# Moving the high halves of the hi/lo float32r splits from GpSimd to VectorE and ScalarE, in the attention and expert phases

A Trainium2 kernel in raw Bass, reviewed for correctness before it was run.

## The reference

~~~python
import numpy as np
import jax
import jax.numpy as jnp
def _softmax(x, axis=-1):
    return jax.nn.softmax(x, axis=axis)
def _gelu(x):
    return jax.nn.gelu(x, approximate=True)
def _silu(x):
    return jax.nn.silu(x)
def _sigmoid(x):
    return jax.nn.sigmoid(x)
def _layernorm(x, axis=-1, eps=1e-05):
    m = jnp.mean(x, axis=axis, keepdims=True)
    v = jnp.var(x, axis=axis, keepdims=True)
    return (x - m) / jnp.sqrt(v + eps)
def _scatter_add(tgt, idx, src, axis=0):
    return tgt.at[idx].add(src)
def _segment_sum(src, seg, n):
    return jax.ops.segment_sum(src, seg, n)
kernel_name = 'mk_seq_postln_d1_jaxref_r8_536120'
def setup_inputs(seed: int=0):
    np.random.seed(seed)
    _w = jnp.asarray
    def _L0_attn_setup():
        import jax, jax.numpy as jnp
        import numpy as np
        D_HEAD = 128
        ROTARY_BASE = 1250
        INF_APPROX = 1e+30
        def _rope(x):
            B, T, H, D = x.shape
            pos = jnp.arange(T, dtype=jnp.float32)
            dims = jnp.arange(D // 2, dtype=jnp.float32)
            ang_freqs = jnp.power(float(ROTARY_BASE), -dims / (D // 2))
            radians = pos[:, None] * ang_freqs[None, :]
            cos = jnp.cos(radians)[None, :, None, :].astype(x.dtype)
            sin = jnp.sin(radians)[None, :, None, :].astype(x.dtype)
            even, odd = jnp.split(x, 2, axis=-1)
            return jnp.concatenate([even * cos - odd * sin, even * sin + odd * cos], axis=-1)
        key = jax.random.key(seed)
        kx, kq, kk, kv, ko = jax.random.split(key, 5)
        B, T, M, H, D = (2, 256, 256, 16, 128)
        n_layer = 24
        x = jax.random.normal(kx, (B, T, M), dtype=jnp.float32)
        w_aq = jax.random.normal(kq, (H, M, D), dtype=jnp.float32) * M ** (-0.5)
        w_ak = jax.random.normal(kk, (H, M, D), dtype=jnp.float32) * M ** (-0.5)
        w_av = jax.random.normal(kv, (H, M, D), dtype=jnp.float32) * M ** (-0.5)
        w_ao = jax.random.normal(ko, (H, D, M), dtype=jnp.float32) * (2 * M * n_layer) ** (-0.5)
        return {'x': x, 'w_aq': w_aq, 'w_ak': w_ak, 'w_av': w_av, 'w_ao': w_ao}
    _L0_attn_in = _L0_attn_setup()
    def _L0_ffn_setup():
        import jax, jax.numpy as jnp
        import numpy as np
        DIM = 256
        EXPERT_DIM = 128
        N_EXPERTS = 16
        TOPK = 2
        N_SHARED = 1
        B, T = (4, 256)
        key = jax.random.key(seed)
        ks = jax.random.split(key, 9)
        s = 0.02
        return {'x': jax.random.normal(ks[0], (B, T, DIM), jnp.float32), 'router_w': jax.random.normal(ks[1], (N_EXPERTS, DIM), jnp.float32) * s, 'router_bias': jnp.zeros((N_EXPERTS,), jnp.float32), 'Wu': jax.random.normal(ks[2], (N_EXPERTS, DIM, EXPERT_DIM), jnp.float32) * s, 'Wg': jax.random.normal(ks[3], (N_EXPERTS, DIM, EXPERT_DIM), jnp.float32) * s, 'Wd': jax.random.normal(ks[4], (N_EXPERTS, EXPERT_DIM, DIM), jnp.float32) * s, 'Su': jax.random.normal(ks[5], (N_SHARED, DIM, EXPERT_DIM * TOPK), jnp.float32) * s, 'Sg': jax.random.normal(ks[6], (N_SHARED, DIM, EXPERT_DIM * TOPK), jnp.float32) * s, 'Sd': jax.random.normal(ks[7], (N_SHARED, EXPERT_DIM * TOPK, DIM), jnp.float32) * s}
    _L0_ffn_in = _L0_ffn_setup()
    _d = {'L0_attn_x': _L0_attn_in['x'], 'L0_attn_w_aq': _L0_attn_in['w_aq'], 'L0_attn_w_ak': _L0_attn_in['w_ak'], 'L0_attn_w_av': _L0_attn_in['w_av'], 'L0_attn_w_ao': _L0_attn_in['w_ao'], 'L0_ffn_router_w': _L0_ffn_in['router_w'], 'L0_ffn_router_bias': _L0_ffn_in['router_bias'], 'L0_ffn_Wu': _L0_ffn_in['Wu'], 'L0_ffn_Wg': _L0_ffn_in['Wg'], 'L0_ffn_Wd': _L0_ffn_in['Wd'], 'L0_ffn_Su': _L0_ffn_in['Su'], 'L0_ffn_Sg': _L0_ffn_in['Sg'], 'L0_ffn_Sd': _L0_ffn_in['Sd']}
    _x0 = _d['L0_attn_x']
    _d['L0_attn_x'] = jax.random.normal(jax.random.fold_in(jax.random.key(seed), 1), (1, 1024, 256), dtype=_x0.dtype)
    del _x0
    return _d
def reference(L0_attn_x, L0_attn_w_aq, L0_attn_w_ak, L0_attn_w_av, L0_attn_w_ao, L0_ffn_router_w, L0_ffn_router_bias, L0_ffn_Wu, L0_ffn_Wg, L0_ffn_Wd, L0_ffn_Su, L0_ffn_Sg, L0_ffn_Sd):
    def _L0_attn_ref(x, w_aq, w_ak, w_av, w_ao):
        import jax, jax.numpy as jnp
        import numpy as np
        D_HEAD = 128
        ROTARY_BASE = 1250
        INF_APPROX = 1e+30
        def _rope(x):
            B, T, H, D = x.shape
            pos = jnp.arange(T, dtype=jnp.float32)
            dims = jnp.arange(D // 2, dtype=jnp.float32)
            ang_freqs = jnp.power(float(ROTARY_BASE), -dims / (D // 2))
            radians = pos[:, None] * ang_freqs[None, :]
            cos = jnp.cos(radians)[None, :, None, :].astype(x.dtype)
            sin = jnp.sin(radians)[None, :, None, :].astype(x.dtype)
            even, odd = jnp.split(x, 2, axis=-1)
            return jnp.concatenate([even * cos - odd * sin, even * sin + odd * cos], axis=-1)
        q = jnp.einsum('btm,hmd->bthd', x, w_aq)
        k = jnp.einsum('btm,hmd->bthd', x, w_ak)
        v = jnp.einsum('btm,hmd->bthd', x, w_av)
        q = _rope(q)
        k = _rope(k)
        s = jnp.einsum('bihd,bjhd->bhij', q, k) / D_HEAD
        T = x.shape[1]
        i = jnp.arange(T)[:, None]
        j = jnp.arange(T)[None, :]
        mask = (i < j).astype(s.dtype)[None, None, :, :]
        s = s - INF_APPROX * mask
        p = jax.nn.softmax(s, axis=-1)
        o = jnp.einsum('bhij,bjhd->bihd', p, v)
        r = jnp.einsum('bihd,hdm->bim', o, w_ao)
        return r
    def _L0_ffn_ref(x, router_w, router_bias, Wu, Wg, Wd, Su, Sg, Sd):
        import jax, jax.numpy as jnp
        import numpy as np
        DIM = 256
        EXPERT_DIM = 128
        N_EXPERTS = 16
        TOPK = 2
        N_SHARED = 1
        B, T = (4, 256)
        Bx, Tx, D = x.shape
        flat = x.reshape(Bx * Tx, D)
        logits = flat @ router_w.T
        scores = jax.nn.softmax(logits, axis=-1)
        _, topk_idx = jax.lax.top_k(logits + router_bias, TOPK)
        topk_scores = jnp.take_along_axis(scores, topk_idx, axis=-1)
        topk_scores = topk_scores / topk_scores.sum(-1, keepdims=True)
        combine = jnp.einsum('nk,nke->ne', topk_scores, jax.nn.one_hot(topk_idx, N_EXPERTS, dtype=scores.dtype))
        out = jnp.zeros_like(flat)
        for e in range(N_EXPERTS):
            h = jax.nn.silu(flat @ Wu[e]) * (flat @ Wg[e])
            out = out + combine[:, e:e + 1] * (h @ Wd[e])
        for s in range(N_SHARED):
            out = out + jax.nn.silu(flat @ Su[s]) * (flat @ Sg[s]) @ Sd[s]
        return out.reshape(Bx, Tx, D)
    x = L0_attn_x
    x = _layernorm(x + _L0_attn_ref(x, L0_attn_w_aq, L0_attn_w_ak, L0_attn_w_av, L0_attn_w_ao), axis=-1)
    x = _layernorm(x + _L0_ffn_ref(x, L0_ffn_router_w, L0_ffn_router_bias, L0_ffn_Wu, L0_ffn_Wg, L0_ffn_Wd, L0_ffn_Su, L0_ffn_Sg, L0_ffn_Sd), axis=-1)
    return x
_drawn_inputs = setup_inputs
def setup_inputs(seed=0):
    import zlib
    import numpy as np
    out = dict(_drawn_inputs(seed))
    spreads = {'L0_ffn_router_bias': (0.0, 0.8)}
    factors = {'L0_attn_w_aq': 8.0,
     'L0_attn_w_ak': 8.0,
     'L0_ffn_router_w': 7.161,
     'L0_ffn_Wu': 6.7,
     'L0_ffn_Wg': 6.616,
     'L0_ffn_Wd': 6.584,
     'L0_ffn_Su': 3.395,
     'L0_ffn_Sg': 3.353,
     'L0_ffn_Sd': 3.352}
    for name, (base, spread) in spreads.items():
        noise = np.random.default_rng([zlib.crc32(name.encode()), seed]).standard_normal(out[name].shape)
        drawn = base * np.exp(spread * noise) if base else spread * noise
        out[name] = jnp.asarray(drawn.astype(out[name].dtype))
    for name, factor in factors.items():
        out[name] = (out[name] * factor).astype(out[name].dtype)
    return out
~~~

## The kernel before

This version passed the check below.

Parts that the change does not touch are left out, as marked.

~~~python
from contextlib import ExitStack
import numpy as np
import concourse.bass as bass
from concourse import mybir
F32 = mybir.dt.float32
F32R = mybir.dt.float32r
BF16 = mybir.dt.bfloat16
U32 = mybir.dt.uint32
ALU = mybir.AluOpType
ACT = mybir.ActivationFunctionType
AX = mybir.AxisListType
P = 128
T, M = 1024, 256
H, D = 16, 128
E, F = 16, 128
NS = 2
MC = M // P
NT = T // P
W = 512
NW = T // W
GT = W // P
EPS = 1e-5
MASKED = -1e30
ROTARY_BASE = 1250
TURNS = {0: [(0, 0, 0), (1, 1, 1)], 1: [(2, 2, 0)], 2: [(4, 3, 0)], 3: [(5, 4, 0)], 4: [(6, 5, 0)],
         5: [(7, 6, 0), (8, 7, 1)], 6: [(10, 8, 0), (11, 9, 1)], 7: [(12, 10, 0), (13, 11, 1)]}
SPREAD = {1: 3, 5: 9}
NEVENT, NTURN = 14, 12
def need(eng, sem, count):
    if not isinstance(count, int) or count > 0:
        eng.wait_ge(sem, count)
def event_no(f, k):
    if isinstance(f, int) and f <= 0:
        return 0 if f < 0 or k in (0, 1, 3) else (1 if k == 2 else k - 2)
    if isinstance(f, int) and f == H and k == SPREAD[1]:
        k -= 1
    return NEVENT * f + k - 2
def turn_no(f, j):
    return NTURN * f + j - 1
def three(eng, out, a, b, start, stop):
    eng.matmul(out, a[0], b[0], start=start, stop=False)
    eng.matmul(out, a[0], b[1], start=False, stop=False)
    return eng.matmul(out, a[1], b[0], start=False, stop=stop)
def turned_at(f, i):
    return (f, i) not in ((0, 0), (H, 1))
def attend_walk(eng, step):
    for i in range(NT):
        step(0, 0, 0, i)
    with eng.Fori(0, 3) as it:
        for s in range(NT, 5 * NT):
            step(4 * it + s // NT, 2 * it + s // NT // 2, s // NT, s % NT)
    for s in range(13 * NT, H * NT):
        step(s // NT, s // NT // 2, s // NT, s % NT)
    step(H, H // 2, H, 0)
    step(H, H // 2, H, 1)
def chunk_at(f, p, fs, i):
    first, last = isinstance(f, int) and f == 0, isinstance(f, int) and f == H - 1
    if last or isinstance(f, int) and f == H:
        return None
    if fs % 2 == 0:
        kind = ["q0", "k0", "o00", "o10", "q1", "k1", "o01", "o11"][i]
        if kind[0] == "o" and first:
            return None
        number = 8 + [1, 2, 0, 0, 3, 4, 0, 0][i] if first else 8 * f + 5 + i
        return kind, number, 12 * p + 8 + [1, 2, 2, 2, 3, 4, 4, 4][i]
    return ["q0", "k0", "q1", "k1", "v0", "v1", "v2", "v3"][i], 8 * f + 5 + i, 12 * p + 13 + i
def attention(nc, ctx, x, wq, wk, wv, wo, cos_t, sin_t, r_acc):
    def sb(name, shape, dt=F32):
        return ctx.enter_context(nc.sbuf_tensor(name, shape, dt))
    def sem(name):
        return ctx.enter_context(nc.semaphore(name))
# ... lines 72 to 85 left out
    QT = [[sb(f"QT{n}{s}", [P, T], F32R) for s in range(2)] for n in range(2)]
    KT = [[sb(f"KT{n}{s}", [P, T], F32R) for s in range(2)] for n in range(2)]
    V = [[sb(f"V{n}{s}", [P, NT, 2 * D], F32R) for s in range(2)] for n in range(2)]
    probs = sb("probs", [P, 2, T])
    PT = [[sb(f"PT{n}{g}", [P, GT * (g + 1), W], F32R) for g in range(2)] for n in range(2)]
    spread = sb("spread", [P, W])
    o_buf = sb("o_buf", [P, W])
    OT = [[sb(f"OT{n}{s}", [P, T], F32R) for s in range(2)] for n in range(2)]
# ... lines 94 to 97 left out
    S_ps = [ctx.enter_context(nc.psum_tensor(f"S{s}", [P, T], F32)) for s in range(2)]
    turn_ps = [ctx.enter_context(nc.psum_tensor(f"turn{s}", [P, W], F32)) for s in range(2)]
    O_ps = ctx.enter_context(nc.psum_tensor("O", [P, W], F32))
    C_ps = ctx.enter_context(nc.psum_tensor("C", [P, W], F32))
    x_in = [sem(f"x_in{t}") for t in range(NT)]
    tables_in = sem("tables_in")
    qk_in = [sem("qk_in0"), sem("qk_in1")]
    v_in, o_in = sem("v_in"), sem("o_in")
    zeroed, consts = sem("zeroed"), sem("consts")
    xT_full, xT_hi, xT_lo = sem("xT_full"), sem("xT_hi"), sem("xT_lo")
    qk_split, v_split, o_split = sem("qk_split"), sem("v_split"), sem("o_split")
    scores_full = sem("scores_full")
    chunk_full = sem("chunk_full")
    turn_full = sem("turn_full")
    values_full = sem("values_full")
    max_ready = sem("max_ready")
    probs_ready = sem("probs_ready")
    turn_hi = sem("turn_hi")
    turn_lo = sem("turn_lo")
    chunk_act = sem("chunk_act")
    chunk_dve = sem("chunk_dve")
    recip_ready = sem("recip_ready")
    o_scaled = sem("o_scaled")
    o_parted = sem("o_parted")
    roped = sem("roped")
    pool_step = sem("pool_step")
    waited = sem("waited")
    block = ctx.enter_context(nc.Block())
    @block.sync
    def _(sp):
        sp.dma_start(raw_qk[0][:, 0], wq[0].rearrange("(c p) d -> p c d", p=P)).then_inc(qk_in[0], 16)
        sp.dma_start(raw_qk[0][:, 1], wk[0].rearrange("(c p) d -> p c d", p=P)).then_inc(qk_in[0], 16)
        for t in range(NT):
            sp.dma_start(x_tok[:, t], x[0, t * P:(t + 1) * P, :]).then_inc(x_in[t], 16)
        sp.dma_start(cos[:], cos_t).then_inc(tables_in, 16)
        sp.dma_start(sin[:], sin_t).then_inc(tables_in, 16)
        def load_qk(h, slot):
            for n, w in ((0, wq), (1, wk)):
                sp.dma_start(raw_qk[slot][:, n], w[bass.ds(h, 1)].rearrange("o (c p) d -> p (o c) d", p=P)
                             ).then_inc(qk_in[slot], 16)
        def load_v(pair):
            for n in range(2):
                sp.dma_start(raw_v[:, :, n], wv[bass.ds(2 * pair + n, 1)].rearrange(
                    "o (c p) d -> p (o c) d", p=P)).then_inc(v_in, 16)
        def load_o(pair):
            sp.dma_start(raw_o[:], wo[bass.ds(2 * pair, 2)].rearrange("n d m -> d n m")).then_inc(o_in, 16)
        load_v(0)
        load_qk(1, 1)
        load_o(0)
        sp.wait_ge(qk_split, 1)
        load_qk(2, 0)
        sp.wait_ge(v_split, 1)
        load_v(1)
        def frame(f, p, fs):
            last = f if isinstance(f, int) else 0
            if last + 3 < H:
                sp.wait_ge(qk_split, f + 2)
                load_qk(f + 3, (fs + 3) % 2)
            if fs % 2 == 1:
                if last // 2 + 2 < H // 2:
                    sp.wait_ge(v_split, p + 2)
                    load_v(p + 2)
                if last // 2 + 1 < H // 2:
                    sp.wait_ge(o_split, p + 1)
                    load_o(p + 1)
        frame(0, 0, 0)
        with sp.Fori(0, 3) as it:
            for fs in range(1, 5):
                frame(4 * it + fs, 2 * it + fs // 2, fs)
        for f in range(13, H):
            frame(f, f // 2, f)
    @block.gpsimd
    def _(pool):
        nc.gpsimd.memset(ident[:], 0.0).then_inc(zeroed, 1)
        nc.gpsimd.memset(ident_b[:], 0.0).then_inc(zeroed, 1)
        nc.gpsimd.memset(mask[:], 0.0).then_inc(zeroed, 1)
        nc.gpsimd.memset(r_acc[:], 0.0).then_inc(zeroed, 1)
        pool.wait_ge(zeroed, 4)
        for m in (ident, ident_b):
            nc.gpsimd.affine_select(out=m[:], in_=m[:], compare_op=ALU.not_equal, fill=1.0, base=0,
                                    pattern=[[-1, P]], channel_multiplier=1).then_inc(consts, 1)
        nc.gpsimd.affine_select(out=mask[:], in_=mask[:], compare_op=ALU.is_ge, fill=MASKED, base=0,
                                pattern=[[-1, P]], channel_multiplier=1).then_inc(consts, 1)
        done = [0, 0]
        def part(raw, hi, lo, ready):
            pool.sem_inc(waited, 1)
            nc.gpsimd.tensor_copy(hi, raw).then_inc(pool_step, 1)
            done[1] += 1
            pool.wait_ge(pool_step, done[0] + done[1])
            nc.gpsimd.tensor_tensor(lo, raw, hi.bitcast(F32), ALU.subtract).then_inc(ready, 1)
        def part_qk(h, half, slot):
            pool.wait_ge(qk_in[slot], 32 * (half + 1))
            part(raw_qk[slot][:], w_qk[0][slot][:], w_qk[1][slot][:], qk_split)
        def part_v(pair):
            pool.wait_ge(v_in, 32 * (pair + 1))
            part(raw_v[:], w_v[0][:], w_v[1][:], v_split)
        def part_o(pair):
            pool.wait_ge(o_in, 16 * (pair + 1))
            part(raw_o[:], w_o[0][:], w_o[1][:], o_split)
        def rope(kind, dst, number, act_no, dve_no):
            slot, half = "qk".index(kind[0]), int(kind[1])
            cols = slice(half * W, (half + 1) * W)
            pool.wait_ge(chunk_act, act_no)
            nc.gpsimd.tensor_tensor(swapped[slot][:], swapped[slot][:], sin[:, cols], ALU.mult
                                    ).then_inc(pool_step, 1)
            done[1] += 1
            pool.wait_ge(pool_step, done[0] + done[1])
            pool.wait_ge(chunk_dve, dve_no)
            nc.gpsimd.tensor_tensor(rotated[slot][:], rotated[slot][:], swapped[slot][:], ALU.add
                                    ).then_inc(pool_step, 1)
            done[1] += 1
            pool.wait_ge(pool_step, done[0] + done[1])
            bufs = QT if kind[0] == "q" else KT
            part(rotated[slot][:], bufs[0][dst][:, cols], bufs[1][dst][:, cols], roped)
        def part_out(f, fs, g):
            cols = slice(g * W, (g + 1) * W)
            pool.wait_ge(o_scaled, 2 * f + g + 1)
            part(o_buf[:], OT[0][fs % 2][:, cols], OT[1][fs % 2][:, cols], o_parted)
        def step(f, p, fs, i):
            at = f if isinstance(f, int) else 1
            ch = chunk_at(f, p, fs, i)
            if ch and ch[0][0] in "qk":
                rope(ch[0], (fs + 1) % 2, None, ch[2], ch[1])
            if i == 1 and at > 0:
                part_out(f - 1, fs - 1, 1)
            if i == 5 and at < H:
                part_out(f, fs, 0)
            if i == 3 and fs % 2 == 0 and at // 2 + 1 < H // 2:
                pool.wait_ge(chunk_full, 8 if at == 0 else 16 * p + 4)
                part_v(p + 1)
            if i == 4 and fs % 2 == 1:
                pool.wait_ge(chunk_full, 16 * p + 12)
                part_o(p)
            if i == 7 and at + 2 < H:
                part_qk(f + 2, p + 1, fs % 2)
        part_qk(0, 0, 0)
        part_v(0)
        pool.wait_ge(tables_in, 32)
        for n, kind in enumerate(["q0", "k0", "q1", "k1"]):
            rope(kind, 0, None, n + 1, n + 1)
        part_qk(1, 0, 1)
        for i in range(NT):
            step(0, 0, 0, i)
        before = done[1]
        with pool.Fori(0, 3) as it:
            loop_steps = 4 * (4 * 3 + 2 + 1) + 2 + 2
            done[0] = loop_steps * it
            for s in range(NT, 5 * NT):
                step(4 * it + s // NT, 2 * it + s // NT // 2, s // NT, s % NT)
        assert done[1] - before == loop_steps, done[1] - before
        done[0] = 2 * loop_steps
        for s in range(13 * NT, H * NT):
            step(s // NT, s // NT // 2, s // NT, s % NT)
        step(H, H // 2, H, 0)
        step(H, H // 2, H, 1)
    @block.scalar
    def _(act):
        for n in range(NW * MC):
            c, w = n // NW, n % NW
            act.wait_ge(xT_full, n + 1)
            nc.scalar.activation(xT[0][:, c, w * W:(w + 1) * W], S_ps[c][:, w * W:(w + 1) * W],
                                 ACT.Copy).then_inc(xT_hi, 1)
        def read_chunk(kind, pair_slot, number, act_no, rope_no):
            act.wait_ge(chunk_full, number)
            if kind[0] in "qk":
                slot, scale = "qk".index(kind[0]), (1.0 / D if kind[0] == "q" else 1.0)
                need(act, roped, rope_no - 2)
                nc.scalar.activation(swapped[slot][0:D // 2], C_ps[D // 2:D, :], ACT.Copy, scale=scale)
                nc.scalar.activation(swapped[slot][D // 2:D], C_ps[0:D // 2, :], ACT.Copy, scale=scale
                                     ).then_inc(chunk_act, 1)
            else:
                t = 2 * int(kind[1])
                nc.scalar.activation(V[0][pair_slot][:, t:t + 2].rearrange("p a b -> p (a b)"), C_ps[:],
                                     ACT.Copy).then_inc(chunk_act, 1)
        def step(f, p, fs, i):
            at = f if isinstance(f, int) else 1
            ch = chunk_at(f, p, fs, i)
            if ch and ch[0][0] != "o":
                read_chunk(ch[0], (fs // 2 + 1) % 2, ch[1], ch[2],
                           4 * f + 5 + ["q0", "k0", "q1", "k1"].index(ch[0]) if ch[0][0] in "qk" else 0)
            if turned_at(at, i):
                tile = i - 1 if i else NT - 1
                for k, _, part in TURNS[i]:
                    act.wait_ge(turn_full, event_no(f, k))
                    g, n = tile // GT, min(GT, tile + 1 - GT * part)
                    nc.scalar.activation(PT[0][g][:, GT * part:GT * part + n, (tile % GT) * P:(tile % GT + 1) * P],
                                         turn_ps[k % 2][:, 0:n * P].rearrange("p (a b) -> p a b", a=n),
                                         ACT.Copy).then_inc(turn_hi, 1)
            if i == 5 and at < H or i == 1 and at > 0:
                k = SPREAD[i]
                act.wait_ge(turn_full, event_no(f, k))
                need(act, o_scaled, 2 * f + (0 if i == 5 else -1))
                nc.scalar.activation(spread[:], turn_ps[k % 2][:], ACT.Copy).then_inc(turn_hi, 1)
            if at < H:
                act.wait_ge(max_ready, NT * f + i + 1)
                w = (i + 1) * P
                nc.scalar.activation(probs[:, i % 2, 0:w], S_ps[i % 2][:, 0:w], ACT.Exp,
                                     bias=neg_max[:, i:i + 1], accum_out=row_sum[:, i:i + 1]
                                     ).then_inc(probs_ready, 1)
        for n, kind in enumerate(["q0", "k0", "q1", "k1", "v0", "v1", "v2", "v3"]):
            read_chunk(kind, 0, n + 1, n + 1, n + 1)
        attend_walk(act, step)
    @block.vector
    def _(dve):
        for n in range(NW * MC):
            c, w = n // NW, n % NW
            dve.wait_ge(xT_hi, n + 1)
            nc.vector.tensor_tensor(xT[1][:, c, w * W:(w + 1) * W], S_ps[c][:, w * W:(w + 1) * W],
                                    xT[0][:, c, w * W:(w + 1) * W].bitcast(F32), ALU.subtract
                                    ).then_inc(xT_lo, 1)
        def read_chunk(kind, pair_slot, number, act_no, rope_no):
            if kind[0] in "qk":
                slot, half = "qk".index(kind[0]), int(kind[1])
                dve.wait_ge(chunk_act, act_no)
                need(dve, roped, rope_no - 2)
                nc.vector.scalar_tensor_tensor(out=rotated[slot][:], in0=C_ps[:],
                                               scalar=1.0 / D if kind[0] == "q" else 1.0,
                                               in1=cos[:, half * W:(half + 1) * W], op0=ALU.mult,
                                               op1=ALU.mult).then_inc(chunk_dve, 1)
            elif kind[0] == "v":
                t = 2 * int(kind[1])
                dve.wait_ge(chunk_act, act_no)
                nc.vector.tensor_tensor(V[1][pair_slot][:, t:t + 2].rearrange("p a b -> p (a b)"), C_ps[:],
                                        V[0][pair_slot][:, t:t + 2].rearrange("p a b -> p (a b)").bitcast(F32),
                                        ALU.subtract).then_inc(chunk_dve, 1)
            else:
                c, w = int(kind[1]), int(kind[2])
                dve.wait_ge(chunk_full, number)
                nc.vector.tensor_tensor(r_acc[:, c, w * W:(w + 1) * W], C_ps[:],
                                        r_acc[:, c, w * W:(w + 1) * W], ALU.add).then_inc(chunk_dve, 1)
        def reciprocals(f, g):
            dve.wait_ge(probs_ready, NT * f + GT * (g + 1))
            nc.vector.reciprocal(recip[:, g * GT:(g + 1) * GT], row_sum[:, g * GT:(g + 1) * GT]
                                 ).then_inc(recip_ready, 1)
        def step(f, p, fs, i):
            at = f if isinstance(f, int) else 1
            if at < H:
                dve.wait_ge(scores_full, NT * f + i + 1)
                nc.vector.tensor_reduce(neg_max[:, i:i + 1], S_ps[i % 2][:, 0:(i + 1) * P], AX.X, ALU.max,
                                        negate=True).then_inc(max_ready, 1)
            ch = chunk_at(f, p, fs, i)
            if ch:
                read_chunk(ch[0], (fs // 2 + 1) % 2, ch[1], ch[2],
                           4 * f + 5 + ["q0", "k0", "q1", "k1"].index(ch[0]) if ch[0][0] in "qk" else 0)
            if turned_at(at, i):
                tile = i - 1 if i else NT - 1
                for k, j, part in TURNS[i]:
                    dve.wait_ge(turn_hi, event_no(f, k))
                    g, n = tile // GT, min(GT, tile + 1 - GT * part)
                    at_ = (slice(None), slice(GT * part, GT * part + n), slice((tile % GT) * P, (tile % GT + 1) * P))
                    nc.vector.tensor_tensor(PT[1][g][at_],
                                            turn_ps[k % 2][:, 0:n * P].rearrange("p (a b) -> p a b", a=n),
                                            PT[0][g][at_].bitcast(F32), ALU.subtract).then_inc(turn_lo, 1)
            if i == 0 and at > 0:
                reciprocals(f - 1, 1)
            if i == 4 and at < H:
                reciprocals(f, 0)
            if i == 5 and at < H or i == 1 and at > 0:
                n = 2 * f + (1 if i == 5 else 0)
                dve.wait_ge(values_full, n)
                dve.wait_ge(turn_hi, event_no(f, SPREAD[i]))
                need(dve, o_parted, n - 1)
                nc.vector.tensor_tensor(o_buf[:], O_ps[:], spread[:], ALU.mult).then_inc(o_scaled, 1)
        dve.wait_ge(tables_in, 32)
        dve.wait_ge(zeroed, 4)
        for n, kind in enumerate(["q0", "k0", "q1", "k1", "v0", "v1", "v2", "v3"]):
            read_chunk(kind, 0, n + 1, n + 1, n + 1)
        attend_walk(dve, step)
        for n in range(4):
            read_chunk(["o00", "o10", "o01", "o11"][n], 0, 8 * (H - 1) + 5 + n, 0, 0)
    @block.tensor
    def _(pe):
# ... lines 370 to 378 left out
        def chunk(kind, head_slot, pair_slot):
            for c in range(2):
                if kind[0] in "qk":
                    n, w = "qk".index(kind[0]), int(kind[1])
                    ins = three(pe, C_ps[:], [w_qk[a][head_slot][:, n, c] for a in range(2)],
                                [xT[a][:, c, w * W:(w + 1) * W] for a in range(2)], c == 0, c == 1)
                elif kind[0] == "o":
                    m, w = int(kind[1]), int(kind[2])
                    ins = three(pe, C_ps[:], [w_o[a][:, c, m * P:(m + 1) * P] for a in range(2)],
                                [OT[a][c][:, w * W:(w + 1) * W] for a in range(2)], c == 0, c == 1)
            if kind[0] == "v":
                for a in range(2):
                    t = 2 * int(kind[1]) + a
                    for c in range(2):
                        ins = three(pe, C_ps[:, a * M:(a + 1) * M],
                                    [xT[b][:, c, t * P:(t + 1) * P] for b in range(2)],
                                    [w_v[b][:, c].rearrange("p a b -> p (a b)") for b in range(2)],
                                    c == 0, c == 1)
            ins.then_inc(chunk_full, 1)
        def scores(f, fs, i):
            s, w = fs % 2, (i + 1) * P
            need(pe, roped, 4 * f + (2 if i < GT else 4))
# ... lines 401 to 408 left out
            pe.matmul(S_ps[i % 2][:, w - P:w], ident_b[:], mask[:], start=False, stop=True
                      ).then_inc(scores_full, 1)
        def step(f, p, fs, i):
            at = f if isinstance(f, int) else 1
            if at < H:
                scores(f, fs, i)
            ch = chunk_at(f, p, fs, i)
            if ch:
                kind, number, act_no = ch
                pe.wait_ge(chunk_dve, number - 1)
                pe.wait_ge(chunk_act, act_no - (kind[0] != "o"))
                if kind[0] in "qk":
                    pe.wait_ge(qk_split, f + 2)
                elif kind[0] == "v":
                    pe.wait_ge(v_split, p + 2)
                else:
                    pe.wait_ge(o_split, p)
                    pe.wait_ge(o_parted, 2 * f - 1 + int(kind[2]))
                chunk(kind, (fs + 1) % 2, (fs // 2 + 1) % 2)
            if turned_at(at, i):
# ... lines 429 to 464 left out
        for n, kind in enumerate(["q0", "k0", "q1", "k1", "v0", "v1", "v2", "v3"]):
            need(pe, chunk_dve, n)
            need(pe, chunk_act, n)
            if n == 0:
                pe.wait_ge(qk_split, 1)
            if n == 4:
                pe.wait_ge(v_split, 1)
            chunk(kind, 0, 0)
        attend_walk(pe, step)
        for n in range(4):
            kind = ["o00", "o10", "o01", "o11"][n]
            pe.wait_ge(chunk_dve, 8 * (H - 1) + 4 + n)
            pe.wait_ge(o_split, H // 2)
            pe.wait_ge(o_parted, 2 * H - 1 + int(kind[2]))
            chunk(kind, 0, 0)
def unit_walk(eng, unit):
# ... lines 481 to 487 left out
def experts(nc, ctx, x, router_w, router_b, wu, wg, wd, su, sg, sd, r_acc, out):
    def sb(name, shape, dt=F32):
        return ctx.enter_context(nc.sbuf_tensor(name, shape, dt))
    def sem(name):
        return ctx.enter_context(nc.semaphore(name))
    NE = E + NS
    UNITS = NE * NW
# ... lines 495 to 516 left out
    raw_d = [sb(f"raw_d{s}", [P, M]) for s in range(2)]
    w_ug = [[sb(f"w_ug{n}{s}", [P, 2, MC, F], F32R) for s in range(2)] for n in range(2)]
    w_d = [[sb(f"w_d{n}{s}", [P, M], F32R) for s in range(2)] for n in range(2)]
    silu = [sb(f"silu{s}", [P, W]) for s in range(2)]
    gated = [sb(f"gated{s}", [P, W]) for s in range(2)]
    hidden = [[sb(f"hidden{n}{s}", [P, W], F32R) for s in range(2)] for n in range(2)]
    yT = sb("yT", [P, MC, T])
    def ps(name):
        return ctx.enter_context(nc.psum_tensor(name, [P, W], F32))
# ... lines 526 to 528 left out
    x_in, router_in = [sem(f"x1_in{t}") for t in range(NT)], sem("router_in")
    ug_in = [sem("ug_in0"), sem("ug_in1")]
    ident_zero, ident_ready, iota_ready = sem("ident_zero"), sem("ident_ready"), sem("iota_ready")
    r_turned = sem("r_turned")
# ... lines 533 to 538 left out
    rw_turned, rw_ready = sem("rw_turned"), sem("rw_ready")
    logits_full = sem("logits_full")
    shifted, exp_ready = sem("shifted"), sem("exp_ready")
    combine_ready = sem("combine_ready")
    picked_ready = sem("picked_ready")
    weights_hi = sem("weights_hi")
    waited = sem("waited_f")
    parted = sem("parted")
    up_full = sem("up_full")
    gate_full = sem("gate_full")
    down_full = sem("down_full")
    silu_ready = sem("silu_ready")
    product_ready = sem("product_ready")
# ... lines 552 to 557 left out
    def _(sp):
# ... lines 559 to 561 left out
        sp.dma_start(bias[:], router_b.rearrange("(o e) -> o e", o=1).to_broadcast([P, E])
                     ).then_inc(router_in, 16)
        def load(e, slot):
            if isinstance(e, int) and e >= E:
                cols = slice((e - E) * F, (e - E + 1) * F)
                up, gate, down = su[0:1, :, cols], sg[0:1, :, cols], sd[0:1, cols, :]
            else:
                up, gate, down = (w[bass.ds(e, 1)] for w in (wu, wg, wd))
            for n, w in ((0, up), (1, gate)):
                sp.dma_start(raw_ug[slot][:, n], w.rearrange("o (c p) f -> p (o c) f", p=P)
                             ).then_inc(ug_in[slot], 16)
            sp.dma_start(raw_d[slot][:], down.rearrange("o f m -> (o f) m")).then_inc(ug_in[slot], 16)
        def unit(it, n):
            e = 2 * it + n // 2
            if n % 2 == 1 and not (isinstance(e, int) and e + 2 >= NE):
                sp.wait_ge(parted, e + 1)
                load(e + 2, (n // 2) % 2)
# ... lines 579 to 584 left out
        sp.wait_ge(out_done, 16 * NT)
    @block.gpsimd
    def _(pool):
        nc.gpsimd.memset(ident[:], 0.0).then_inc(ident_zero, 1)
        pool.wait_ge(ident_zero, 1)
        nc.gpsimd.affine_select(out=ident[:], in_=ident[:], compare_op=ALU.not_equal, fill=1.0, base=0,
                                pattern=[[-1, P]], channel_multiplier=1).then_inc(ident_ready, 1)
        nc.gpsimd.iota(iota_i[:], pattern=[[1, E]], base=0, channel_multiplier=0).then_inc(iota_ready, 1)
        def part(e, turn, slot):
            pool.wait_ge(ug_in[slot], 48 * (turn + 1))
            pool.sem_inc(waited, 1)
            nc.gpsimd.tensor_copy(w_ug[0][slot][:], raw_ug[slot][:]).then_inc(weights_hi, 1)
            nc.gpsimd.tensor_copy(w_d[0][slot][:], raw_d[slot][:]).then_inc(weights_hi, 1)
            pool.wait_ge(weights_hi, 2 * e + 2)
            nc.gpsimd.tensor_tensor(w_ug[1][slot][:], raw_ug[slot][:], w_ug[0][slot][:].bitcast(F32),
                                    ALU.subtract)
            nc.gpsimd.tensor_tensor(w_d[1][slot][:], raw_d[slot][:], w_d[0][slot][:].bitcast(F32),
                                    ALU.subtract).then_inc(parted, 1)
        def unit(it, n):
            u, e = 4 * it + n, 2 * it + n // 2
            if n % 2 == 1 and not (isinstance(e, int) and e + 1 >= NE):
                need(pool, down_full, u - 1)
                part(e + 1, it + (n // 2 + 1) // 2, (n // 2 + 1) % 2)
            pool.wait_ge(hid_hi, u + 1)
            nc.gpsimd.tensor_tensor(hidden[1][n % 2][:], gated[n % 2][:], hidden[0][n % 2][:].bitcast(F32),
                                    ALU.subtract).then_inc(hid_lo, 1)
        part(0, 0, 0)
        unit_walk(pool, unit)
    @block.scalar
    def _(act):
        act.wait_ge(var_ready, 1)
        nc.scalar.activation(small[:, 1], small[:, 0], ACT.Sqrt).then_inc(dev_ready, 1)
        for n in range(MC * NW):
            w, c = n // MC, n % MC
            act.wait_ge(x1_turned, n + 1)
            nc.scalar.activation(xT[0][:, c, w * W:(w + 1) * W], Y_ps[c][w][:], ACT.Copy).then_inc(x1T_hi, 1)
        act.wait_ge(shifted, 1)
        nc.scalar.activation(score[:], score[:], ACT.Exp).then_inc(exp_ready, 1)
        def unit(it, n):
            u = 4 * it + n
            act.wait_ge(up_full, u + 1)
            need(act, gated_ready, u - 1)
            nc.scalar.activation(silu[n % 2][:], U_ps[n % 2][:], ACT.Silu).then_inc(silu_ready, 1)
            act.wait_ge(gated_ready, u + 1)
            need(act, down_full, u - 1)
            nc.scalar.activation(hidden[0][n % 2][:], gated[n % 2][:], ACT.Copy).then_inc(hid_hi, 1)
        unit_walk(act, unit)
        act.wait_ge(down_full, UNITS)
        for w in range(NW):
            for m in range(MC):
                nc.scalar.activation(yT[:, m, w * W:(w + 1) * W], Y_ps[m][w][:], ACT.Copy).then_inc(y_copied, 1)
        act.wait_ge(var_ready, 2)
        nc.scalar.activation(small[:, 1], small[:, 0], ACT.Sqrt).then_inc(dev_ready, 1)
    @block.vector
    def _(dve):
        steps = [0]
        def ordered(ins):
            steps[0] += 1
            ins.then_inc(dve_step, 1)
            dve.wait_ge(dve_step, steps[0])
        def add_and_norm(src, dst, turned, ready, which):
            for b in range(NT // 2):
                dve.wait_ge(turned, b + 1)
                if which == 1:
                    dve.wait_ge(x_in[2 * b], 16)
                    dve.wait_ge(x_in[2 * b + 1], 16)
                both = slice(2 * b, 2 * b + 2)
                ordered(nc.vector.tensor_tensor(dst[:, both].rearrange("p t m -> p (t m)"), banks[b][:],
                                                src[:, both].rearrange("p t m -> p (t m)"), ALU.add))
                for t in range(2 * b, 2 * b + 2):
                    ins = nc.vector.bn_stats(stats[:, t], dst[:, t])
                ordered(ins)
            for t in range(NT):
                ins = nc.vector.bn_aggr(mean_var[:, t], stats[:, t])
            ordered(ins)
            nc.vector.tensor_scalar(small[:, 0], mean_var[:, :, 1], EPS, None, ALU.add).then_inc(var_ready, 1)
            dve.wait_ge(dev_ready, which)
            ordered(nc.vector.reciprocal(small[:, 2], small[:, 1]))
            ordered(nc.vector.tensor_tensor(small[:, 3], small[:, 2], small[:, 0], ALU.mult))
            ordered(nc.vector.tensor_tensor(small[:, 4], small[:, 3], small[:, 1], ALU.add))
            ordered(nc.vector.tensor_scalar(small[:, 5], small[:, 4], 0.5, None, ALU.mult))
            ordered(nc.vector.reciprocal(small[:, 6], small[:, 5]))
            for t in range(NT):
                nc.vector.tensor_scalar(dst[:, t], dst[:, t], mean_var[:, t, 0:1], small[:, 6, t:t + 1],
                                        ALU.subtract, ALU.mult).then_inc(ready, 1)
        add_and_norm(x1, x1, r_turned, x1_ready, 1)
        for n in range(MC * NW):
            w, c = n // MC, n % MC
            cols = slice(w * W, (w + 1) * W)
            dve.wait_ge(x1T_hi, n + 1)
            nc.vector.tensor_tensor(xT[1][:, c, cols], Y_ps[c][w][:], xT[0][:, c, cols].bitcast(F32),
                                    ALU.subtract).then_inc(x1T_lo, 1)
        dve.wait_ge(rw_turned, 1)
# ... lines 678 to 705 left out
        ordered(nc.vector.reciprocal(small[:, 2], small[:, 1]))
        ordered(nc.vector.tensor_tensor(score[:], score[:], per_token(small[:, 2]), ALU.mult))
        ordered(nc.vector.tensor_tensor(score[:], score[:], chosen[:, 0], ALU.mult))
        ordered(nc.vector.tensor_reduce(small[:, 3], score[:], AX.X, ALU.add))
        ordered(nc.vector.reciprocal(small[:, 4], small[:, 3]))
        nc.vector.tensor_tensor(combine[:], score[:], per_token(small[:, 4]), ALU.mult).then_inc(combine_ready, 1)
        def pick(e, slot):
            nc.vector.tensor_copy(picked[slot][:], combine[:, :, bass.ds(e, 1)].rearrange("p t o -> p (t o)")
                                  ).then_inc(picked_ready, 1)
        dve.wait_ge(combine_ready, 1)
        pick(0, 0)
        def unit(it, n):
            u, e, s = 4 * it + n, 2 * it + n // 2, n % 2
            shared = isinstance(u, int) and u >= E * NW
            dve.wait_ge(silu_ready, u + 1)
            dve.wait_ge(gate_full, u + 1)
            need(dve, hid_lo, u - 1)
            dst = gated[s] if shared else silu[s]
            ins = nc.vector.tensor_tensor(dst[:], G_ps[:], silu[s][:], ALU.mult)
            if not shared:
                ins.then_inc(product_ready, 1)
                dve.wait_ge(product_ready, u + 1)
                ins = nc.vector.tensor_tensor(gated[s][:], B_ps[:], silu[s][:], ALU.mult)
            ins.then_inc(gated_ready, 1)
            if s == 0 and not (isinstance(e, int) and e + 1 >= E):
                pick(e + 1, (n // 2 + 1) % 2)
        unit_walk(dve, unit)
        add_and_norm(x1, y, y_turned, y_ready, 2)
    @block.tensor
    def _(pe):
# ... lines 736 to 764 left out
        def down(v, n):
# ... lines 766 to 769 left out
            for m in range(MC):
                ins = three(pe, Y_ps[m][w][:], [w_d[a][e % 2][:, m * P:(m + 1) * P] for a in range(2)],
                            [hidden[a][s][:] for a in range(2)], first, last)
            ins.then_inc(down_full, 1)
        def unit(it, n):
            u, e, slot, w = 4 * it + n, 2 * it + n // 2, (n // 2) % 2, n % 2
            shared = isinstance(u, int) and u >= E * NW
# ... lines 777 to 799 left out
_INS = ['L0_attn_x', 'L0_attn_w_aq', 'L0_attn_w_ak', 'L0_attn_w_av', 'L0_attn_w_ao', 'L0_ffn_router_w',
        'L0_ffn_router_bias', 'L0_ffn_Wu', 'L0_ffn_Wg', 'L0_ffn_Wd', 'L0_ffn_Su', 'L0_ffn_Sg', 'L0_ffn_Sd']
def layer(nc, x, wq, wk, wv, wo, router_w, router_b, wu, wg, wd, su, sg, sd, cos_t, sin_t, out):
    with nc.sbuf_tensor("r_acc", [P, MC, T], F32) as r_acc:
# ... lines 804 to 812 left out
def kernel(**inputs):
# ... lines 814 to 820 left out
    for name, a in arrays.items():
        args.append(nc.dram_tensor(name, a.shape, mybir.dt.from_np(a.dtype), kind="ExternalInput").ap())
    args.append(nc.dram_tensor("out", (1, T, M), F32, kind="ExternalOutput").ap())
# ... lines 824 to 826 left out
~~~

## The change

Each float32 operand of a matmul is split into a rounded float32r high half and a float32r remainder, and GpSimd previously made both for the attention and expert weights, the rotated q/k chunks and the scaled attention outputs. The change leaves only the subtraction on GpSimd. VectorE now copies the high halves of the weights, and ScalarE copies those of the rotated q/k chunks and of the scaled attention outputs, usually one step after the value is produced. Dedicated counters (`qk_hi`, `v_hi`, `o_w_hi`, `sin_done`, `rope_sum`, `rope_hi`, `o_hi`) replace the running `pool_step` count, so GpSimd can use the common `attend_walk`.

~~~diff
--- before.py
+++ after.py
@@ -42,8 +42,10 @@
     eng.matmul(out, a[0], b[1], start=False, stop=False)
     return eng.matmul(out, a[1], b[0], start=False, stop=stop)
 def turned_at(f, i):
     return (f, i) not in ((0, 0), (H, 1))
+def rotation_no(f, kind):
+    return 4 * f + 5 + ["q0", "k0", "q1", "k1"].index(kind)
 def attend_walk(eng, step):
     for i in range(NT):
         step(0, 0, 0, i)
     with eng.Fori(0, 3) as it:
@@ -117,12 +119,15 @@
     chunk_act = sem("chunk_act")
     chunk_dve = sem("chunk_dve")
     recip_ready = sem("recip_ready")
     o_scaled = sem("o_scaled")
+    o_hi = sem("o_hi")
     o_parted = sem("o_parted")
+    sin_done = sem("sin_done")
+    rope_sum = sem("rope_sum")
+    rope_hi = sem("rope_hi")
     roped = sem("roped")
-    pool_step = sem("pool_step")
-    waited = sem("waited")
+    qk_hi, v_hi, o_w_hi = sem("qk_hi"), sem("v_hi"), sem("o_w_hi")
     block = ctx.enter_context(nc.Block())
     @block.sync
     def _(sp):
         sp.dma_start(raw_qk[0][:, 0], wq[0].rearrange("(c p) d -> p c d", p=P)).then_inc(qk_in[0], 16)
@@ -177,80 +182,64 @@
             nc.gpsimd.affine_select(out=m[:], in_=m[:], compare_op=ALU.not_equal, fill=1.0, base=0,
                                     pattern=[[-1, P]], channel_multiplier=1).then_inc(consts, 1)
         nc.gpsimd.affine_select(out=mask[:], in_=mask[:], compare_op=ALU.is_ge, fill=MASKED, base=0,
                                 pattern=[[-1, P]], channel_multiplier=1).then_inc(consts, 1)
-        done = [0, 0]
-        def part(raw, hi, lo, ready):
-            pool.sem_inc(waited, 1)
-            nc.gpsimd.tensor_copy(hi, raw).then_inc(pool_step, 1)
-            done[1] += 1
-            pool.wait_ge(pool_step, done[0] + done[1])
+        def low(raw, hi, lo, hi_sem, count, ready):
+            pool.wait_ge(hi_sem, count)
             nc.gpsimd.tensor_tensor(lo, raw, hi.bitcast(F32), ALU.subtract).then_inc(ready, 1)
-        def part_qk(h, half, slot):
-            pool.wait_ge(qk_in[slot], 32 * (half + 1))
-            part(raw_qk[slot][:], w_qk[0][slot][:], w_qk[1][slot][:], qk_split)
-        def part_v(pair):
-            pool.wait_ge(v_in, 32 * (pair + 1))
-            part(raw_v[:], w_v[0][:], w_v[1][:], v_split)
-        def part_o(pair):
-            pool.wait_ge(o_in, 16 * (pair + 1))
-            part(raw_o[:], w_o[0][:], w_o[1][:], o_split)
-        def rope(kind, dst, number, act_no, dve_no):
+        def low_qk(h, slot):
+            low(raw_qk[slot][:], w_qk[0][slot][:], w_qk[1][slot][:], qk_hi, h + 1, qk_split)
+        def low_v(pair):
+            low(raw_v[:], w_v[0][:], w_v[1][:], v_hi, pair + 1, v_split)
+        def low_o(pair):
+            low(raw_o[:], w_o[0][:], w_o[1][:], o_w_hi, pair + 1, o_split)
+        def rotate(kind, number, act_no, dve_no):
             slot, half = "qk".index(kind[0]), int(kind[1])
-            cols = slice(half * W, (half + 1) * W)
             pool.wait_ge(chunk_act, act_no)
-            nc.gpsimd.tensor_tensor(swapped[slot][:], swapped[slot][:], sin[:, cols], ALU.mult
-                                    ).then_inc(pool_step, 1)
-            done[1] += 1
-            pool.wait_ge(pool_step, done[0] + done[1])
+            nc.gpsimd.tensor_tensor(swapped[slot][:], swapped[slot][:], sin[:, half * W:(half + 1) * W],
+                                    ALU.mult).then_inc(sin_done, 1)
             pool.wait_ge(chunk_dve, dve_no)
+            pool.wait_ge(sin_done, number)
             nc.gpsimd.tensor_tensor(rotated[slot][:], rotated[slot][:], swapped[slot][:], ALU.add
-                                    ).then_inc(pool_step, 1)
-            done[1] += 1
-            pool.wait_ge(pool_step, done[0] + done[1])
+                                    ).then_inc(rope_sum, 1)
+        def low_rotated(kind, dst, number):
+            cols = slice(int(kind[1]) * W, (int(kind[1]) + 1) * W)
             bufs = QT if kind[0] == "q" else KT
-            part(rotated[slot][:], bufs[0][dst][:, cols], bufs[1][dst][:, cols], roped)
-        def part_out(f, fs, g):
+            low(rotated["qk".index(kind[0])][:], bufs[0][dst][:, cols], bufs[1][dst][:, cols],
+                rope_hi, number, roped)
+        def low_out(f, fs, g):
             cols = slice(g * W, (g + 1) * W)
-            pool.wait_ge(o_scaled, 2 * f + g + 1)
-            part(o_buf[:], OT[0][fs % 2][:, cols], OT[1][fs % 2][:, cols], o_parted)
+            low(o_buf[:], OT[0][fs % 2][:, cols], OT[1][fs % 2][:, cols], o_hi, 2 * f + g + 1, o_parted)
         def step(f, p, fs, i):
             at = f if isinstance(f, int) else 1
             ch = chunk_at(f, p, fs, i)
             if ch and ch[0][0] in "qk":
-                rope(ch[0], (fs + 1) % 2, None, ch[2], ch[1])
-            if i == 1 and at > 0:
-                part_out(f - 1, fs - 1, 1)
-            if i == 5 and at < H:
-                part_out(f, fs, 0)
+                rotate(ch[0], rotation_no(f, ch[0]), ch[2], ch[1])
+            before = chunk_at(f, p, fs, i - 1) if i else None
+            if before and before[0][0] in "qk":
+                low_rotated(before[0], (fs + 1) % 2, rotation_no(f, before[0]))
+            if i == 2 and at > 0:
+                low_out(f - 1, fs - 1, 1)
+            if i == 6:
+                low_out(f, fs, 0)
             if i == 3 and fs % 2 == 0 and at // 2 + 1 < H // 2:
-                pool.wait_ge(chunk_full, 8 if at == 0 else 16 * p + 4)
-                part_v(p + 1)
+                low_v(p + 1)
             if i == 4 and fs % 2 == 1:
-                pool.wait_ge(chunk_full, 16 * p + 12)
-                part_o(p)
+                low_o(p)
             if i == 7 and at + 2 < H:
-                part_qk(f + 2, p + 1, fs % 2)
-        part_qk(0, 0, 0)
-        part_v(0)
+                low_qk(f + 2, fs % 2)
+        low_qk(0, 0)
+        low_v(0)
         pool.wait_ge(tables_in, 32)
-        for n, kind in enumerate(["q0", "k0", "q1", "k1"]):
-            rope(kind, 0, None, n + 1, n + 1)
-        part_qk(1, 0, 1)
-        for i in range(NT):
-            step(0, 0, 0, i)
-        before = done[1]
-        with pool.Fori(0, 3) as it:
-            loop_steps = 4 * (4 * 3 + 2 + 1) + 2 + 2
-            done[0] = loop_steps * it
-            for s in range(NT, 5 * NT):
-                step(4 * it + s // NT, 2 * it + s // NT // 2, s // NT, s % NT)
-        assert done[1] - before == loop_steps, done[1] - before
-        done[0] = 2 * loop_steps
-        for s in range(13 * NT, H * NT):
-            step(s // NT, s // NT // 2, s // NT, s % NT)
-        step(H, H // 2, H, 0)
-        step(H, H // 2, H, 1)
+        kinds = ["q0", "k0", "q1", "k1"]
+        for n, kind in enumerate(kinds):
+            rotate(kind, n + 1, n + 1, n + 1)
+            if n:
+                low_rotated(kinds[n - 1], 0, n)
+        low_rotated("k1", 0, 4)
+        low_qk(1, 1)
+        attend_walk(pool, step)
+        low_out(H - 1, H - 1, 1)
     @block.scalar
     def _(act):
         for n in range(NW * MC):
             c, w = n // NW, n % NW
@@ -268,14 +257,22 @@
             else:
                 t = 2 * int(kind[1])
                 nc.scalar.activation(V[0][pair_slot][:, t:t + 2].rearrange("p a b -> p (a b)"), C_ps[:],
                                      ACT.Copy).then_inc(chunk_act, 1)
+        def high_rotated(kind, dst, number):
+            cols = slice(int(kind[1]) * W, (int(kind[1]) + 1) * W)
+            act.wait_ge(rope_sum, number)
+            nc.scalar.activation((QT if kind[0] == "q" else KT)[0][dst][:, cols],
+                                 rotated["qk".index(kind[0])][:], ACT.Copy).then_inc(rope_hi, 1)
+        def high_out(f, fs, g):
+            act.wait_ge(o_scaled, 2 * f + g + 1)
+            nc.scalar.activation(OT[0][fs % 2][:, g * W:(g + 1) * W], o_buf[:], ACT.Copy).then_inc(o_hi, 1)
         def step(f, p, fs, i):
             at = f if isinstance(f, int) else 1
             ch = chunk_at(f, p, fs, i)
             if ch and ch[0][0] != "o":
                 read_chunk(ch[0], (fs // 2 + 1) % 2, ch[1], ch[2],
-                           4 * f + 5 + ["q0", "k0", "q1", "k1"].index(ch[0]) if ch[0][0] in "qk" else 0)
+                           rotation_no(f, ch[0]) if ch[0][0] in "qk" else 0)
             if turned_at(at, i):
                 tile = i - 1 if i else NT - 1
                 for k, _, part in TURNS[i]:
                     act.wait_ge(turn_full, event_no(f, k))
@@ -287,19 +284,35 @@
                 k = SPREAD[i]
                 act.wait_ge(turn_full, event_no(f, k))
                 need(act, o_scaled, 2 * f + (0 if i == 5 else -1))
                 nc.scalar.activation(spread[:], turn_ps[k % 2][:], ACT.Copy).then_inc(turn_hi, 1)
+            before = chunk_at(f, p, fs, i - 1) if i else None
+            if before and before[0][0] in "qk":
+                high_rotated(before[0], (fs + 1) % 2, rotation_no(f, before[0]))
+            if i == 2 and at > 0:
+                high_out(f - 1, fs - 1, 1)
+            if i == 6:
+                high_out(f, fs, 0)
             if at < H:
                 act.wait_ge(max_ready, NT * f + i + 1)
                 w = (i + 1) * P
                 nc.scalar.activation(probs[:, i % 2, 0:w], S_ps[i % 2][:, 0:w], ACT.Exp,
                                      bias=neg_max[:, i:i + 1], accum_out=row_sum[:, i:i + 1]
                                      ).then_inc(probs_ready, 1)
         for n, kind in enumerate(["q0", "k0", "q1", "k1", "v0", "v1", "v2", "v3"]):
             read_chunk(kind, 0, n + 1, n + 1, n + 1)
+            if 1 <= n <= 4:
+                high_rotated(["q0", "k0", "q1", "k1"][n - 1], 0, n)
         attend_walk(act, step)
+        high_out(H - 1, H - 1, 1)
     @block.vector
     def _(dve):
+        def high_first():
+            dve.wait_ge(qk_in[0], 32)
+            nc.vector.tensor_copy(w_qk[0][0][:], raw_qk[0][:]).then_inc(qk_hi, 1)
+            dve.wait_ge(v_in, 32)
+            nc.vector.tensor_copy(w_v[0][:], raw_v[:]).then_inc(v_hi, 1)
+        high_first()
         for n in range(NW * MC):
             c, w = n // NW, n % NW
             dve.wait_ge(xT_hi, n + 1)
             nc.vector.tensor_tensor(xT[1][:, c, w * W:(w + 1) * W], S_ps[c][:, w * W:(w + 1) * W],
@@ -324,8 +337,17 @@
                 c, w = int(kind[1]), int(kind[2])
                 dve.wait_ge(chunk_full, number)
                 nc.vector.tensor_tensor(r_acc[:, c, w * W:(w + 1) * W], C_ps[:],
                                         r_acc[:, c, w * W:(w + 1) * W], ALU.add).then_inc(chunk_dve, 1)
+        def high_qk(h, turn, slot):
+            dve.wait_ge(qk_in[slot], 32 * (turn + 1))
+            nc.vector.tensor_copy(w_qk[0][slot][:], raw_qk[slot][:]).then_inc(qk_hi, 1)
+        def high_v(pair):
+            dve.wait_ge(v_in, 32 * (pair + 1))
+            nc.vector.tensor_copy(w_v[0][:], raw_v[:]).then_inc(v_hi, 1)
+        def high_o(pair):
+            dve.wait_ge(o_in, 16 * (pair + 1))
+            nc.vector.tensor_copy(w_o[0][:], raw_o[:]).then_inc(o_w_hi, 1)
         def reciprocals(f, g):
             dve.wait_ge(probs_ready, NT * f + GT * (g + 1))
             nc.vector.reciprocal(recip[:, g * GT:(g + 1) * GT], row_sum[:, g * GT:(g + 1) * GT]
                                  ).then_inc(recip_ready, 1)
@@ -337,9 +359,9 @@
                                         negate=True).then_inc(max_ready, 1)
             ch = chunk_at(f, p, fs, i)
             if ch:
                 read_chunk(ch[0], (fs // 2 + 1) % 2, ch[1], ch[2],
-                           4 * f + 5 + ["q0", "k0", "q1", "k1"].index(ch[0]) if ch[0][0] in "qk" else 0)
+                           rotation_no(f, ch[0]) if ch[0][0] in "qk" else 0)
             if turned_at(at, i):
                 tile = i - 1 if i else NT - 1
                 for k, j, part in TURNS[i]:
                     dve.wait_ge(turn_hi, event_no(f, k))
@@ -347,8 +369,16 @@
                     at_ = (slice(None), slice(GT * part, GT * part + n), slice((tile % GT) * P, (tile % GT + 1) * P))
                     nc.vector.tensor_tensor(PT[1][g][at_],
                                             turn_ps[k % 2][:, 0:n * P].rearrange("p (a b) -> p a b", a=n),
                                             PT[0][g][at_].bitcast(F32), ALU.subtract).then_inc(turn_lo, 1)
+            if i == 2 and fs % 2 == 0 and at // 2 + 1 < H // 2:
+                dve.wait_ge(chunk_full, 8 if at == 0 else 16 * p + 4)
+                high_v(p + 1)
+            if i == 3 and fs % 2 == 1:
+                dve.wait_ge(chunk_full, 16 * p + 12)
+                high_o(p)
+            if i == 6 and at + 2 < H:
+                high_qk(f + 2, p + 1, fs % 2)
             if i == 0 and at > 0:
                 reciprocals(f - 1, 1)
             if i == 4 and at < H:
                 reciprocals(f, 0)
@@ -357,8 +387,9 @@
                 dve.wait_ge(values_full, n)
                 dve.wait_ge(turn_hi, event_no(f, SPREAD[i]))
                 need(dve, o_parted, n - 1)
                 nc.vector.tensor_tensor(o_buf[:], O_ps[:], spread[:], ALU.mult).then_inc(o_scaled, 1)
+        high_qk(1, 0, 1)
         dve.wait_ge(tables_in, 32)
         dve.wait_ge(zeroed, 4)
         for n, kind in enumerate(["q0", "k0", "q1", "k1", "v0", "v1", "v2", "v3"]):
             read_chunk(kind, 0, n + 1, n + 1, n + 1)
@@ -541,9 +572,8 @@
     shifted, exp_ready = sem("shifted"), sem("exp_ready")
     combine_ready = sem("combine_ready")
     picked_ready = sem("picked_ready")
     weights_hi = sem("weights_hi")
-    waited = sem("waited_f")
     parted = sem("parted")
     up_full = sem("up_full")
     gate_full = sem("gate_full")
     down_full = sem("down_full")
@@ -589,27 +619,22 @@
         pool.wait_ge(ident_zero, 1)
         nc.gpsimd.affine_select(out=ident[:], in_=ident[:], compare_op=ALU.not_equal, fill=1.0, base=0,
                                 pattern=[[-1, P]], channel_multiplier=1).then_inc(ident_ready, 1)
         nc.gpsimd.iota(iota_i[:], pattern=[[1, E]], base=0, channel_multiplier=0).then_inc(iota_ready, 1)
-        def part(e, turn, slot):
-            pool.wait_ge(ug_in[slot], 48 * (turn + 1))
-            pool.sem_inc(waited, 1)
-            nc.gpsimd.tensor_copy(w_ug[0][slot][:], raw_ug[slot][:]).then_inc(weights_hi, 1)
-            nc.gpsimd.tensor_copy(w_d[0][slot][:], raw_d[slot][:]).then_inc(weights_hi, 1)
-            pool.wait_ge(weights_hi, 2 * e + 2)
+        def low(e, slot):
+            pool.wait_ge(weights_hi, e + 1)
             nc.gpsimd.tensor_tensor(w_ug[1][slot][:], raw_ug[slot][:], w_ug[0][slot][:].bitcast(F32),
                                     ALU.subtract)
             nc.gpsimd.tensor_tensor(w_d[1][slot][:], raw_d[slot][:], w_d[0][slot][:].bitcast(F32),
                                     ALU.subtract).then_inc(parted, 1)
         def unit(it, n):
             u, e = 4 * it + n, 2 * it + n // 2
             if n % 2 == 1 and not (isinstance(e, int) and e + 1 >= NE):
-                need(pool, down_full, u - 1)
-                part(e + 1, it + (n // 2 + 1) // 2, (n // 2 + 1) % 2)
+                low(e + 1, (n // 2 + 1) % 2)
             pool.wait_ge(hid_hi, u + 1)
             nc.gpsimd.tensor_tensor(hidden[1][n % 2][:], gated[n % 2][:], hidden[0][n % 2][:].bitcast(F32),
                                     ALU.subtract).then_inc(hid_lo, 1)
-        part(0, 0, 0)
+        low(0, 0)
         unit_walk(pool, unit)
     @block.scalar
     def _(act):
         act.wait_ge(var_ready, 1)
@@ -666,9 +691,14 @@
             ordered(nc.vector.reciprocal(small[:, 6], small[:, 5]))
             for t in range(NT):
                 nc.vector.tensor_scalar(dst[:, t], dst[:, t], mean_var[:, t, 0:1], small[:, 6, t:t + 1],
                                         ALU.subtract, ALU.mult).then_inc(ready, 1)
+        def high(turn, slot):
+            dve.wait_ge(ug_in[slot], 48 * (turn + 1))
+            nc.vector.tensor_copy(w_ug[0][slot][:], raw_ug[slot][:])
+            nc.vector.tensor_copy(w_d[0][slot][:], raw_d[slot][:]).then_inc(weights_hi, 1)
         add_and_norm(x1, x1, r_turned, x1_ready, 1)
+        high(0, 0)
         for n in range(MC * NW):
             w, c = n // MC, n % MC
             cols = slice(w * W, (w + 1) * W)
             dve.wait_ge(x1T_hi, n + 1)
@@ -715,8 +745,11 @@
         dve.wait_ge(combine_ready, 1)
         pick(0, 0)
         def unit(it, n):
             u, e, s = 4 * it + n, 2 * it + n // 2, n % 2
+            if s == 1 and not (isinstance(e, int) and e + 1 >= NE):
+                need(dve, down_full, u - 1)
+                high(it + (n // 2 + 1) // 2, (n // 2 + 1) % 2)
             shared = isinstance(u, int) and u >= E * NW
             dve.wait_ge(silu_ready, u + 1)
             dve.wait_ge(gate_full, u + 1)
             need(dve, hid_lo, u - 1)
~~~

## The check

The check is the build for the chip, then a run in the instruction-level simulator with its race detector on. The run must end, and the outputs must be finite and agree with the reference within bounds. The ways it can end:

A. it passes
B. a data race: two accesses to the same memory (SBUF, PSUM or DRAM) that nothing orders, a PSUM bank conflict among them
C. a semaphore race: a wait that different increments can meet, or an increment or clear that is not ordered with a wait and can change what the wait sees
D. deadlock or hang: instructions wait on each other for ever, whether the build finds the cycle, the simulator stops, or the run times out
E. NaN or inf turns up in an output or on the way
F. wrong values: finite, but they differ from the reference by more than the check allows
G. a read of memory that was never written or still holds another tile's data, or an access out of bounds
H. the build refuses the kernel: no space, an operand or instruction that the hardware rules do not allow, or a check of the builder such as low-precision accumulation
I. the chip stops the program with an error

## The review, before the run

**Rotation chain.**
- `rotation_no` gives 4f+5..4f+8 in frame f, after 1..4 in the prologue. Frames 0..14 rotate four times each, so every counter ends at 64.
- Order per chunk: Pool multiply (`sin_done`), Pool add (`rope_sum`), ACT copy (`rope_hi`), Pool subtract (`roped`).
- ACT's rewrite of `swapped` and DVE's rewrite of `rotated` wait for `roped` >= number-2. That count follows both the ACT and the Pool read of the same slot.
- Tightest case is an odd frame, with q0, k0, q1, k1 at steps 0..3. q1 at step 2 needs `roped` for q0. Pool step 1 supplies it after `rotate(k0)` and ACT step 1's `high_rotated(q0)`, neither of which needs step 2. k1 at step 3 needs Pool step 2's `low_rotated(k0)`, placed before `low_out`. No cycle.
- Prologue: ACT n=1..4 issues highs 1..4, and reads at n=2 and n=3 need `roped` 1 and 2. Pool delivers each after the preceding high.

**QT/KT reuse.** ACT now writes `QT[0][dst]` in frame f, which PE read in frame f-1. ACT's Exp at (f-1, 7) waited for `max_ready`, which follows `scores_full`. Pool's write of half 1 follows through `rope_hi`.

**Output chain.**
- `o_scaled`, `o_hi` and `o_parted` all count 2f+g+1. DVE rewrites `o_buf` only after `need(dve, o_parted, n - 1)`, hence after both readers.
- g=0 is split at step 6 and g=1 at step 2 of the next frame. Frame H has only steps 0 and 1, so the final `high_out(H - 1, H - 1, 1)` and `low_out` supply count 32.
- `OT` slot 0, g=0: PE reads it in o00/o10 at steps 2 and 3 of an even frame. ACT reads q1 at step 4 before writing at step 6.
- Slot 0, g=1: o11 is at step 7, and ACT reads q0 in the next frame first. Frame 15 has no chunks; there `o_scaled` follows `values_full` from a later PE instruction.
- ACT step 2 waits for DVE step 1, which needs only ACT's earlier spread copy and PE's values. No cycle.

**Attention weights.**
- `high_qk` at step 6 writes slot fs%2, last read by PE in frame f-1, whose chunks DVE has consumed. Turn p+1 equals (f+2)//2, also in the loop.
- `high_v` waits for `chunk_full` 16p+4, the v3 chunk of frame 2p-1 (8 for frame 0).
- `high_o` waits for 16p+12, the o11 chunk of frame 2p. At p=7 this is 124, reached in frame 14.
- Pool's earlier reads of these high halves are ordered through `qk_split`, `v_split` and `o_split`, which PE waits on.
- SP reloads raw buffers only after those same counts, which follow both readers. So a later DMA increment cannot satisfy an earlier `qk_in`, `v_in` or `o_in` wait.
- Startup: the first loads need no split count, so `high_first` and `high_qk(1, 0, 1)` can finish.

**Experts.**
- `weights_hi` now counts one per expert and `low` waits for e+1. The first copy carries no increment and relies on in-order completion, as ACT's first half of `swapped` already does.
- At odd u=2e+1 DVE needs `down_full` >= 2e before overwriting the slot of expert e-1.
- The PE body is hidden. The old Pool wait required down(2e-1) before expert e+1's weights could be split, and ACT waits on the same count. A down lag of one or two units needs no gating of u.
- `ug_in` turns match the old formula.

**Build and numerics.** There are no new buffers, and attention holds about 42 semaphores. Shapes are those of the old copies. ACT Copy already writes float32r. DVE already writes float32r through `tensor_tensor`.

**Least trust:** DVE's new `down_full` wait against the hidden PE order, then the DVE float32r copies after register-count waits inside loops.

A 87%, B 4%, C 1%, D 3%, E 0.5%, F 1.5%, G 0.5%, H 2%, I 0.5%.

Forecast: A.

## The result

The version passed the check.

## Why

The pass shows that the build accepted the kernel, the race detector found nothing, the run ended, and the outputs agreed with the reference. No earlier try and no run with a part left out is shown. The reasons below are therefore read from the code, and the slips named are not run.

**High halves that PE reads without a wait of its own.** For these operands the printed PE code still waits on `roped`, `o_parted`, `qk_split`, `v_split` and `o_split`, which Pool increments, and on none of the new counters. Each increment comes from `low`, after `pool.wait_ge(hi_sem, count)`. The ACT or DVE copy is therefore ordered before PE through Pool. The same link covers Pool's read of the raw data: DVE waits on `qk_in` before it increments `qk_hi`, so Pool can drop its own DMA wait. A `low` of the weights without that first wait would have raced on both.

**Rotation.** `rotation_no` numbers frame f as 4f+5 to 4f+8, after 1 to 4 in the prologue. `sin_done`, `rope_sum`, `rope_hi` and `roped` each rise once per chunk.
- The q/k chunks sit at steps 0, 1, 4, 5 or 0 to 3. The test `if i else None` therefore never loses one at a frame's end; a q/k chunk at step 7 would have been dropped.
- A lag of two steps would have hung odd frames. In ACT's step 2, `read_chunk` for q1 waits for q0's `roped`. The copy that leads to that count would have stood later in the same step.

**Attention outputs.** `o_hi` must reach 32. Frame H has only steps 0 and 1, so the last increment comes from `high_out(H - 1, H - 1, 1)` after the walk. Without it, Pool's last `low_out` would stop at 31.
- DVE rewrites `o_buf` only after `need(dve, o_parted, n - 1)`, which follows both readers.
- `OT` is reused safely because DVE waits on `chunk_full` for each o chunk before it raises the later `o_scaled` that lets ACT overwrite that part.

**Attention weights.** The waits for 16p+4 and 16p+12 name the v3 chunk of frame 2p-1 and the o11 chunk of frame 2p (for p = 0, `chunk_full` 8, the last prologue chunk, and 12, k1 of frame 0). DVE has already consumed all of these, so the waits cannot block on PE. `high_qk` in frame f overwrites a slot that PE last read for chunks of frame f-1, or of the prologue when f = 0; DVE has consumed those too.

**Experts.** At u = 2e+1 DVE waits for `down_full` of 2e, which covers both units of expert e-1, whose slot it overwrites. This wait moved from Pool to DVE together with the copies. Had it been left on Pool, nothing printed would have kept DVE from overwriting `w_d` weights that PE was still reading. `weights_hi` now rises once per expert, on the second copy, and `low` waits for e+1. The old target of 2e+2 would have asked for 2 where the first `high` gives 1.

**Numerics.** `low` subtracts the high half as stored, so the remainder follows whatever rounding the new engine applies.

**What is not settled.** The PE order of `down`, of the values products and of the turns is left out above. That the new waits on `down_full` and `o_scaled` close no cycle is shown by the run ending, not by the printed lines. The pass also does not show how large the numerical margin is, or whether the change made the kernel faster.

## On a chip

In `high`, the copy into `w_ug[0]` has no increment and relies on the later copy's increment. The VectorE page says that a same-engine read after a write is not safe without a semaphore, but it does not say whether a later instruction's increment proves an earlier one's writes for another engine, so this is open on a chip. Nothing shown states how ScalarE and VectorE round to float32r on the chip.

## The review in hindsight

The forecast was right. The deciding step was to follow every new counter to its end and every reused buffer back to its last reader. The review found the final `o_hi` of 32 supplied after the walk, and `roped` for q0 supplied by step 1 before q1 needs it. It also found the moved `down_full` wait covering expert e-1.

It named the `down_full` wait against the left-out PE order as least trusted and kept 3% for a hang, which was fair.

There is one small flaw. For the output chain it wrote "No cycle" after saying that DVE's step 1 needs "only ACT's earlier spread copy and PE's values". PE's `values_full` is produced in lines left out above, so a cycle there could not be ruled out by reading. The sentence also leaves out `o_parted`, on which DVE waits just before that write. The twin wait, ACT's step 6 on the `o_scaled` from DVE's step 5, was not worked out either. The caution given to the expert phase belonged here too.

The argument for `OT` through later PE chunks is correct, though for frame 15 it rests on PE lines left out above, and a shorter one was at hand: DVE itself waits on the o chunks before it raises the `o_scaled` in question.

## What to carry to other kernels

When one engine's work is handed to another, move with it every wait that protected its source or its destination, and check that the old engine still gets its ordering through the new engine's semaphore. Recount each new counter over prologue, loop and tail, since work delayed by a step can leave a last item that something after the walk must issue. For each delayed copy, check that its engine does not wait, earlier in its own code, on a count that the copy itself leads to. The VectorE and GpSimd pages both warn that program order alone does not make every read after a write safe, so keep an explicit count such as `sin_done`, or an explicit drain, between dependent instructions of one of these engines.
